# A change to a kernel

A Trainium2 kernel in raw Bass. Each change is traced through the code before it is run; then its result is given, and at the end why.

## The inputs

From the reference program:

~~~python
kernel_name = 'mk_gnn_preln_d2_gnn_r8_6b447d'
~~~

The reference program's inputs, by name, type and shape:

~~~text
x: float32 [1250, 512]
src: int32 [40000]
dst: int32 [40000]
edge_type_32: int32 [40000]
edge_weight1: float32 [40000, 1]
L0_gnn_bases: float32 [8, 512, 512]
L0_gnn_w_comp: float32 [32, 8]
L0_gnn_h_bias: float32 [512]
L1_gnn_W: float32 [512, 512]
L1_gnn_b: float32 [512]
~~~

## The kernel

This version passes the check below. Parts that the changes do not touch are left out, as marked.

~~~python
import concourse.bass as bass
from concourse import mybir
from contextlib import ExitStack
import math
def gnn_kernel(nc, x, src, dst, etype, ew, bases, w_comp, h_bias, W1, b1, out):
    f32, bf16, f16 = mybir.dt.float32, mybir.dt.bfloat16, mybir.dt.float16
    i32, u32, u16 = mybir.dt.int32, mybir.dt.uint32, mybir.dt.uint16
    ALU = mybir.AluOpType
    ACT = mybir.ActivationFunctionType
    AX = mybir.AxisListType
    P = 128
    N, D = x.shape
    E = src.shape[0]
    R, NB = w_comp.shape
    FT = D // P
    NT = -(-N // P)
    XROWS = [min(P, N - P * i) for i in range(NT)]
    EP, EC = 125, E // 125
# ... lines 19 to 25 left out
    TN = 64
    HA = NT // 2
    NTI = 2 * NT
# ... lines 29 to 31 left out
    TORDER = [t for p in PORDER for t in sorted(PAIR[p])]
    TROWS = [min(TN, N - TN * t) for t in range(NTI)]
# ... lines 34 to 45 left out
    SLOTS = [-(-int(E * share(i) + 2.0 * math.sqrt(E * share(i) * (1 - share(i)))) // P) for i in TORDER]
    WIN = [min(TN, 3 + math.ceil(1.2 * P * 2 * math.sqrt(N * min(TN * (i + 1), N)) / E)) for i in TORDER]
    S0 = [sum(SLOTS[:r]) for r in range(NTI)]
    SL = sum(SLOTS)
    LAST = [S0[r] + SLOTS[r] - 1 for r in range(NTI)]
# ... lines 51 to 57 left out
    BQ = 4
    BATCHES = [(s, min(BQ, S0[r] + SLOTS[r] - s), r) for r in range(NTI) for s in range(S0[r], S0[r] + SLOTS[r], BQ)]
    BATCH_AT = [n for n, (s, k, r) in enumerate(BATCHES) for _ in range(k)]
    SRING = 3
    WPACK, WBITS, WLOAD = 4, 6, 6
    assert TN <= 1 << WBITS
    VB = 8
    VN = SLP // VB
    NVAL = -(-SL // VB)
    VEARLY = 3
    SLV = NVAL * VB
    rec_d = nc.dram_tensor("edge_records", [E + P, 4], f32, kind="Internal").ap()
    tab0_d = nc.dram_tensor("rows_layer0", [N, ROW], f16, kind="Internal").ap()
    xbase_d = nc.dram_tensor("x_base", [N, D], f32, kind="Internal").ap()
# ... lines 72 to 74 left out
    with ctx:
        def sb(name, shape, dt):
            return ctx.enter_context(nc.sbuf_tensor(name, shape, dt))
        def sem(name):
            return ctx.enter_context(nc.semaphore(name))
        room_b = sb("room_b", [P, (NB + 2) * FT * D], f32)
        base_in = room_b[:, :].rearrange("p (n f o) -> p n f o", f=FT, o=D)
# ... lines 82 to 92 left out
        b1_t = sb("b1_t", [P, D], f32)
        hb_t = sb("hb_t", [P, D], f32)
# ... lines 95 to 102 left out
        wtT = sb("wtT", [P, SLV], f32)
        typ16 = sb("typ16", [P, C0, P], bf16)
# ... lines 105 to 108 left out
        oh_ad = sb("oh_ad", [P, SRING, BQ, HA * WMAX], bf16)
        oh_t = sb("oh_t", [P, 2, VB // 4, P], bf16)
        val_f = sb("val_f", [P, 2, VB, NB], f32)
# ... lines 112 to 117 stand in the diff
        ones_b = ones[:, :].bitcast(bf16).rearrange("p (c k) -> p c k", k=2)[:, :, 1]
        iota_n = sb("iota_n", [P, HA * WMAX + 1], f32)[:, :]
        assert HA * WMAX >= TN
        slot_row = sb("slot_row", [P, P], bf16)
        row_of = sb("row_of", [P, P // 4], bf16)
        band = sb("band", [P, VB // 4, P], bf16)
        masks = sb("masks", [P, 2, BQ, WMAX], bf16)
        column = sb("column", [P, 4], f32)
        part_f, zeros, eps_t, eps0_t = (column[:, k:k + 1] for k in range(4))
# ... lines 127 to 134 left out
        SQ_EW, SQ_WC, SQ_W, SQ_B, SQ_BASE, NSQ = 0, 1, 2, 3, 4, 4 + NB
        sq = sb("sq", [P, NSQ], f32)
# ... lines 137 to 139 left out
        SC_V, SC_W, SC_U, SC_BASE, NSC = range(5)
# ... lines 141 to 144 left out
        scale, unscale = scale_i[:, :].bitcast(f32), unscale_i[:, :].bitcast(f32)
        unscale_x = sb("unscale_x", [P, 1], f32)
        def carve(words, at=0):
            state = [at]
            def take(dt, n):
                a = state[0]
                state[0] += n if dt in (f32, i32, u32) else -(-n // 2)
                assert state[0] <= words.shape[1], (state[0], words.shape)
                return words[:, a:state[0]].bitcast(dt)
            return take
# ... lines 155 to 160 stand in the diff
        oh_lt = take_c(bf16, NTI * EC)[0:EP, :].rearrange("p (r c) -> p r c", c=EC)
        past = take_c(f32, 4)
        t_i = take_z(i32, EC)[0:EP, :]
        ga = take_z(bf16, EC)[0:EP, :]
        iota_i = take_z(i32, P)
        blk_c = take_z(i32, P)
        part_i = take_z(i32, 1)
        blk_i = take_z(i32, 1)
        ident_fac = take_z(bf16, 2 * P).rearrange("p (s c) -> p s c", s=2)
        blk, wc, wbm = take_z(f32, 1), take_z(f32, NB), take_z(f32, 4)
        wblk = take_z(f32, 4 * NB).rearrange("p (t b) -> p t b", b=NB)
# ... lines 172 to 178 left out
        iota_f = take_w(f32, P)
        take_h = carve(x1_t[:, :, :].rearrange("p k d -> p (k d)"))
        e_src, e_dst, e_typ = (take_h(i32, EC)[0:EP, :] for _ in range(3))
        e_wt = carve(h_t[:, :])(f32, EC)[0:EP, :]
        take_h3 = carve(hT_t[:, :, :, :].rearrange("p s f n -> p (s f n)").bitcast(f32))
        e_nxt = take_h3(i32, EC)[0:EP, :]
        viol_s = take_h3(f32, 1)[0:EP, :]
        b_row = sel[:, :, :, :].rearrange("p r k c -> p (r k c)")[0:1, 0:D]
        squares = val[:, :, :].rearrange("p t b -> p (t b)")
        junk = squares[:, SLV * NB - FT * D // 2:].bitcast(bf16)
# ... lines 189 to 192 left out
        viol = take_g(f32, EC)[0:EP, :]
# ... lines 194 to 201 left out
        assert NSAME + SL + 1 < 2 * SLP
        win_c = carve(c_i[:, :, :].rearrange("p k c -> p (k c)"))(f32, SLV)
# ... lines 204 to 210 stand in the diff
        PBANK = [(PB, PB2)[q % 2] for q in range(NT)]
        def table_of(i):
            return table_z[0:XROWS[i], i, :, :] if i < TZ else table_c[0:XROWS[i], i - TZ, :, :]
# ... lines 214 to 239 stand in the diff
            def edge_units(s):
# ... lines 241 to 303 left out
        for q in range(NT):
            at = ends[q] + (0 if any(p == q + 1 for p, _, _ in PROD[ends[q]]) else 1)
            gap = 7 if at < SL - 14 else 1
            STEPS[at].append(("x1", q))
            if q + 1 < NT:
                STEPS[min(at + gap, SL + NV - 3)].append(("turn", q))
                STEPS[min(at + 2 * gap, SL + NV - 2)].append(("proj", q))
        for q in range(NT - 1):
# ... lines 312 to 320 stand in the diff
        s_iota = sem("s_iota")
        s_fill = sem("s_fill")
        s_edst = sem("s_edst")
        s_enxt = sem("s_enxt")
        s_edges = sem("s_edges")
        s_wc = sem("s_wc")
        s_brow = sem("s_brow")
# ... lines 328 to 333 stand in the diff
        s_ident_fac = sem("s_ident_fac")
        s_rec = sem("s_rec")
        s_rec_out = sem("s_rec_out")
        s_xbase = sem("s_xbase")
# ... lines 338 to 343 left out
        s_tr = sem("s_tr")
# ... lines 345 to 349 left out
        s_cols = sem("s_cols")
        s_sq0 = sem("s_sq0")
        s_zero_sq = sem("s_zero_sq")
        s_sqt = [sem("s_sqt0"), sem("s_sqt1")]
        s_sqd = [sem("s_sqd0"), sem("s_sqd1")]
# ... lines 355 to 360 stand in the diff
        s_nmr0 = sem("s_nmr0")
# ... lines 362 to 365 left out
        s_types = sem("s_types")
        s_oht = sem("s_oht")
        s_look = sem("s_look")
        s_band = sem("s_band")
# ... lines 370 to 372 left out
        s_val = sem("s_val")
# ... lines 374 to 386 left out
        s_sqb = sem("s_sqb")
# ... lines 388 to 436 left out
        def shared_free(eng, use):
            n = SHARED.index(use)
            kind, k = SHARED[n - 1] if n else ("first", 0)
            if kind == "types":
                eng.wait_ge(s_oht, k + 1)
            elif kind == "look":
                eng.wait_ge(s_vsum, k + 1)
            elif kind == "turn":
                eng.wait_ge(s_hlo, k + 1)
            elif kind == "proj":
                eng.wait_ge(s_ub, k + 1)
            elif kind == "wt":
                eng.wait_ge(s_wlo, k + 1)
            elif kind == "largest":
                eng.wait_ge(s_sqd[1], 1)
            else:
                eng.wait_ge(s_sqread, 1 if kind == "first" else 2)
# ... lines 454 to 485 left out
        def _(sp):
            for lo, hi in ECUT:
                sp.dma_start(e_dst[lo:hi, :], dst.rearrange("(p c) -> p c", p=EP)[lo:hi, :]).then_inc(s_edst, 16)
            for lo, hi in ECUT:
# ... lines 490 to 495 stand in the diff
            for lo, hi, side in ((0, HA, 0), (HA, NT - 1, 1)):
# ... lines 497 to 508 stand in the diff
                sp.dma_start(tab0_d[P * i:P * i + XROWS[i], 0:2 * D],
# ... lines 510 to 522 stand in the diff
                        sp.dma_start(x_row[p:p + n, :], x[d:d + n, :]).then_inc(s_any_out, 16)
                    sp.wait_ge(s_any_out, 32 * (2 * i + 1))
                    sp.wait_ge(s_any_fin, i + 1)
                    for d, n, p in halves(i):
                        sp.dma_start(xbase_d[d:d + n, :], any_x[p:p + n, i, :]).then_inc(s_any_out, 16)
# ... lines 528 to 532 left out
            def load_x(q):
# ... lines 534 to 541 stand in the diff
                sp.wait_ge(s_x1, q + 1)
# ... lines 543 to 618 left out
        def _(act):
# ... lines 620 to 629 left out
            for t in range(4):
                act.dma_start(wc[R * t:R * (t + 1), :], w_comp[:, :]).then_inc(s_wc, 16)
            act.dma_start(b_row, b1.rearrange("(p d) -> p d", p=1)).then_inc(s_brow, 16)
            act.wait_ge(s_edst, 32)
            a.copy(rec[:, :, 1], e_dst).then_inc(s_rec, 1)
# ... lines 635 to 640 left out
            act.dma_start(rec_d[E:E + P, :], past).then_inc(s_rec_out, 16)
# ... lines 642 to 651 stand in the diff
            for i in range(NT):
                r = XROWS[i]
                a.activation(x_in[0:r, i, :], x_in[0:r, i, :], ACT.Relu, bias=nmr[0:r, i:i + 1],
                             scale=rstd[0:r, i:i + 1]).then_inc(s_h0, 1)
# ... lines 656 to 658 left out
            def val_hi(v):
                act.wait_ge(s_valf, v + 1)
                a.copy(val_parts[:, VB * v:VB * (v + 1), :, 1], val_f[:, v % 2, :, :]).then_inc(s_valhi, 1)
# ... lines 662 to 681 stand in the diff
                with act.Fori(0, EC) as j:
# ... lines 683 to 690 left out
                act.wait_ge(s_any_xi, 1)
# ... lines 692 to 700 stand in the diff
                    act.wait_ge(s_blo, NB)
                act.wait_ge(s_used, LAST[r] + 1)
                for f in range(FT):
                    a.activation(zt[q % 2][:, 0, f, :, TN * h:TN * (h + 1)], zbank(f), ACT.Copy, scale=ZDOWN).then_inc(s_hi, 1)
# ... lines 705 to 708 left out
            def split_base(n):
# ... lines 710 to 713 left out
                a.activation(base_hl[:, n, 0, :, :], base_in[:, n + 2, :, :], ACT.Copy,
                             scale=scale[:, SC_BASE:SC_BASE + 1]).then_inc(s_bhi, 1)
# ... lines 716 to 718 left out
            def normalise(q):
# ... lines 720 to 725 left out
                a.activation(h_t[0:r, :], x1_t[0:r, q % 2, :], ACT.Relu, bias=nmr[0:r, q:q + 1],
                             scale=rstd[0:r, q:q + 1]).then_inc(s_h1, 1)
            def turned(q):
# ... lines 729 to 732 left out
                a.copy(hT_t[:, 0, :, 0:r], PS[:, MB, :].rearrange("p (f n) -> p f n", f=FT)[:, :, 0:r]).then_inc(s_hhi, 1)
            def scaled_u(q):
# ... lines 735 to 740 left out
                a.activation(u_part(i, 0)[0:r, :], u_t[0:r, i, :], ACT.Copy, scale=dis_up[0:r, i:i + 1]).then_inc(s_uhi, 1)
            for s in range(VEND):
                for kind, k in STEPS[s]:
                    if kind == "flush":
# ... lines 745 to 752 stand in the diff
                        split_w(k)
                    elif kind == "x1":
# ... lines 755 to 771 left out
        def _(dve):
            v = nc.vector
            chain = [0]
            def link(ins):
                ins.then_inc(s_link, 1)
                chain[0] += 1
                dve.wait_ge(s_link, chain[0])
# ... lines 779 to 802 left out
            for c in range(C0):
                last = v.tensor_scalar(v3[:, c:c + 1], part_f[:, :], float(P * c), None, ALU.add)
# ... lines 805 to 811 left out
            def moments0(i):
                r = XROWS[i]
                dve.wait_ge(s_xin[i], 16)
                link(v.bn_stats(stats[0:r, :], x_in[0:r, i, :]))
# ... lines 816 to 821 stand in the diff
            v.tensor_copy(d_v[:, 0:1], a_v[:, 0:1])
            link(v.tensor_tensor(d_v[:, 1:NTI], a_v[:, 1:NTI], a_v[:, 0:NTI - 1], ALU.subtract))
            link(v.tensor_tensor(prod, steps, d_v.unsqueeze(1).to_broadcast([P, C0, NTI]), ALU.mult))
# ... lines 825 to 829 left out
                moments0(i)
# ... lines 831 to 843 stand in the diff
            link(v.tensor_scalar(bw_f, win_p, -1.0, float(TN), ALU.mult, ALU.add))
# ... lines 845 to 847 left out
            for c in range(C0):
                v.tensor_scalar(padr[:, c, :, 1], padr[:, c, :, 1], bw_f[:, c:c + 1], None, ALU.subtract).then_inc(s_loc, 1)
            for c in range(C0):
                v.tensor_copy(typ16[:, c, :], padr[:, c, :, 2]).then_inc(s_loc, 1)
            def low(i):
                dve.wait_ge(s_h0hi, i + 1)
                t = table_of(i)
                v.tensor_tensor(t[:, 1, :], x_in[0:XROWS[i], i, :], t[:, 0, :], ALU.subtract).then_inc(s_h0lo, 1)
            def columns_max(n):
                dve.wait_ge(s_sqt[n], 1)
                link(v.tensor_reduce(sq_max[0:NSQ, :], PS[0:NSQ, MB, 0:P], AX.X, ALU.max))
                v.tensor_scalar(sq_diag[0:NSQ, :], ident[0:NSQ, 0:NSQ], sq_max[0:NSQ, :], None, ALU.mult).then_inc(s_sqd[n], 1)
            def columns_read(n):
# ... lines 861 to 883 stand in the diff
            v.tensor_tensor(same[:, 0:NSAME], row_f[:, REP:SL], row_f[:, 0:NSAME], ALU.is_equal)
            low(3)
            dve.wait_ge(s_tr, 1)
# ... lines 887 to 889 left out
            v.tensor_scalar(have, have, -float(E) / P, None, ALU.add).then_inc(s_have, 1)
            low(4)
            low(5)
            dve.wait_ge(s_tr, 2)
            v.tensor_copy(srcs[:, :], PS[:, 2, 0:SLV]).then_inc(s_srcs, 1)
# ... lines 895 to 899 left out
            link(v.tensor_tensor(hops[:, 0:SL], begin[:, 1:SL + 1], gap_max, ALU.subtract))
            link(v.tensor_tensor(hops[:, 0:SL], hops[:, 0:SL], begin[:, 0:SL], ALU.is_gt))
# ... lines 902 to 918 stand in the diff
                link(v.tensor_scalar(he, bd.bitcast(i32), 23, None, ALU.logical_shift_right))
                link(v.tensor_scalar(he, he, 3.0, None, ALU.add))
                link(v.tensor_scalar(he, he, 1, None, ALU.logical_shift_right))
                v.tensor_scalar(sc, he, -1.0, 127.0 + 79.0, ALU.mult, ALU.add)
                link(v.tensor_scalar(us, he, 127.0 - 79.0, None, ALU.add))
                v.tensor_scalar(sc, sc, 23, None, ALU.logical_shift_left)
                link(v.tensor_scalar(us, us, 23, None, ALU.logical_shift_left))
            HH = 1.001 * D
            dve.wait_ge(s_okmm, 1)
            link(v.tensor_scalar(ok3, PS[:, 0, 0:3], 0.0, None, ALU.is_equal))
            link(v.tensor_reduce(ok, ok3, AX.X, ALU.min))
# ... lines 930 to 945 stand in the diff
                    dve.wait_ge(s_look, k - 1)
                v.tensor_scalar(oh_t[:, k % 2, :, :].rearrange("p j e -> p (j e)"), PS[:, MB, 0:VB // 4 * P], rel[:, :], None,
                                ALU.is_equal).then_inc(s_oht, 1)
                if k + 1 < NVAL:
                    slots_band(k + 1)
            def values_full(k):
                dve.wait_ge(s_look, k + 1)
                if k >= 2:
                    dve.wait_ge(s_val, k - 1)
                v.reduce_sum(val_f[:, k % 2, :, :].rearrange("p (j t) b -> p j (t b)", t=4),
                             PS[:, MB, 0:3 * VB * NB].rearrange("p (j s c) -> p j c s", s=3, c=4 * NB), AX.X).then_inc(s_vsum, 1)
                dve.wait_ge(s_vsum, k + 1)
                v.tensor_tensor(val_f[:, k % 2, :, :], val_f[:, k % 2, :, :],
                                wtT[:, VB * k:VB * (k + 1)].unsqueeze(2).to_broadcast([P, VB, NB]),
                                ALU.mult).then_inc(s_valf, 1)
            def values_low(k):
                hi, lo = (val_parts[:, VB * k:VB * (k + 1), :, s] for s in (1, 0))
                dve.wait_ge(s_valhi, k + 1)
                v.tensor_tensor(lo, val_f[:, k % 2, :, :], hi, ALU.subtract).then_inc(s_val, 1)
            def codes(lo, hi):
                at = slice(lo, hi)
                link(v.tensor_scalar(tile_s[:, at], srcs[:, at], P.bit_length() - 1, None, ALU.logical_shift_right))
                link(v.tensor_copy(tile_f[:, at], tile_s[:, at]))
                link(v.tensor_scalar(tile_s[:, at], srcs[:, at], TN.bit_length() - 1, 1, ALU.logical_shift_right, ALU.bitwise_and))
                v.tensor_copy(side_f[:, at], tile_s[:, at])
                link(v.tensor_scalar(code_f[:, at], tile_f[:, at], HA - 0.5, -float(HA), ALU.is_gt, ALU.mult))
                link(v.scalar_tensor_tensor(tile_f[:, at], tile_f[:, at], -float(HA // 2), code_f[:, at], ALU.add, ALU.add))
                link(v.tensor_scalar(side_f[:, at], side_f[:, at], -2.0, 1.0, ALU.mult, ALU.add))
                link(v.tensor_tensor(tile_f[:, at], tile_f[:, at], side_f[:, at], ALU.mult))
                link(v.scalar_tensor_tensor(tile_f[:, at], tile_f[:, at], float(HA // 2), win_c[:, at], ALU.add, ALU.mult))
                link(v.tensor_tensor(code_f[:, at], tile_f[:, at], dloc_f[:, at], ALU.add))
                link(v.tensor_scalar(valid[:, at], valid[:, at], ok, None, ALU.mult))
                v.scalar_tensor_tensor(dloc[:, at], dloc_f[:, at], 1.0, valid[:, at], ALU.add, ALU.mult)
                v.scalar_tensor_tensor(code[:, at], code_f[:, at], 1.0, valid[:, at], ALU.add, ALU.mult).then_inc(s_cols, 1)
            def select(n):
                s, k, r = BATCHES[n]
                w = WIN[r]
                there = n % SRING
                if n >= SRING:
                    before = BATCHES[n - SRING]
                    dve.wait_ge(s_used, before[0] + before[1])
                mask = masks[:, n % 2, 0:k, 0:w]
                if n >= 2:
                    dve.wait_ge(s_sel, n - 1)
                v.tensor_tensor(mask, iota_n[:, 0:w].unsqueeze(1).to_broadcast([P, k, w]),
                                dloc[:, s:s + k].unsqueeze(2).to_broadcast([P, k, w]), ALU.is_equal).then_inc(s_mask, 1)
                v.tensor_tensor(oh_ad[:, there, 0:k, 0:HA * w],
                                iota_n[:, 0:HA * w].unsqueeze(1).to_broadcast([P, k, HA * w]),
                                code[:, s:s + k].unsqueeze(2).to_broadcast([P, k, HA * w]), ALU.is_equal)
                dve.wait_ge(s_mask, n + 1)
# ... lines 996 to 1032 stand in the diff
                with dve.Fori(0, EC) as j:
                    def column(t):
# ... lines 1035 to 1038 left out
                    v.tensor_copy(any_dstf, column(e_dst)).then_inc(s_any_v, 1)
# ... lines 1040 to 1043 left out
                    v.tensor_tensor(any_h, gath[0:EP, 0, 0:D], gath[0:EP, 0, D:2 * D], ALU.add).then_inc(s_any_v, 1)
                    for i in range(NT):
                        for h, t in enumerate(PAIR[i]):
                            there, k = slice(TN * h, TN * (h + 1)), COL[i] // P
                            v.tensor_scalar(any_s[:, i, there], iota_f[0:EP, 0:TN], float(TN * t), any_srcf, ALU.add, ALU.is_equal)
                            last = v.tensor_scalar(any_d[:, k, there], iota_f[0:EP, 0:TN], float(TN * t), any_dstf, ALU.add,
# ... lines 1050 to 1071 left out
                for i in range(NT):
                    r = ROWS[i]
                    dve.wait_ge(s_any_out, 32 * (2 * i + 1))
                    v.tensor_tensor(any_x[0:r, i, :], x_row[0:r, :], any_x[0:r, i, :], ALU.add).then_inc(s_any_fin, 1)
                for i in range(NT):
                    if i:
                        dve.wait_ge(s_any_out, 64 * NT + 32 * i)
                    v.tensor_copy(any_stage, any_c[:, i, :]).then_inc(s_any_fin, 1)
                    dve.wait_ge(s_any_out, 64 * NT + 32 * i + 16)
# ... lines 1081 to 1086 stand in the diff
                    hi, lo = (zt[q % 2][:, s, f, :, TN * h:TN * (h + 1)] for s in range(2))
                    dve.wait_ge(s_hi, FT * r + f + 1)
                    v.scalar_tensor_tensor(lo, zbank(f), ZDOWN, hi, ALU.mult, ALU.subtract).then_inc(s_lo, 1)
# ... lines 1090 to 1095 left out
            def own(r):
# ... lines 1097 to 1100 left out
                at = TN * (i % 2)
# ... lines 1102 to 1158 left out
            def degrees():
# ... lines 1160 to 1164 left out
                v.tensor_scalar(deg_p[:, :], deg[:, :], unscale[:, SC_U:SC_U + 1], None, ALU.mult).then_inc(s_dis, 1)
                dve.wait_ge(s_dis, 1)
            def scaled_u(q):
                i = PORDER[q]
                r = ROWS[i]
# ... lines 1170 to 1177 stand in the diff
                    sent += 1
                for kind, k in STEPS[s]:
# ... lines 1180 to 1183 left out
                    elif kind == "types":
                        one_hot_types(k)
# ... lines 1186 to 1191 stand in the diff
                        scales()
                    elif kind == "bsplit":
# ... lines 1194 to 1217 left out
        def _(pe):
            mm, tr = nc.tensor.matmul, nc.tensor.transpose
            pe.wait_ge(s_ohlt, NTI)
            pe.wait_ge(s_ident, 1)
            for j in range(EC // 20):
                last = mm(PS[:, 0, 0:NTI * 20], ones_b[0:EP, :], oh_lt[:, :, 20 * j:20 * (j + 1)], start=(j == 0),
                          stop=(j == EC // 20 - 1))
            last.then_inc(s_cntmm, 1)
            def columns_of(n):
                tr(PS[0:NSQ, MB, 0:P], sq[:, :], ident[:, :]).then_inc(s_sqt[n], 1)
# ... lines 1228 to 1234 stand in the diff
                mm(PS[0:1, CB, P * c:P * (c + 1)], w_f[:, c:c + 1], ident[:, :], start=True, stop=True)
                last = mm(PS[0:1, PB, P * c:P * (c + 1)], low_f[:, c:c + 1], ident[:, :], start=True, stop=True)
            last.then_inc(s_slotmm, 1)
            for bank, field in ((1, 1), (2, 0), (3, 3)):
                for c in range(C0):
                    last = tr(PS[:, bank, P * c:P * (c + 1)], padr[:, c, :, field], ident[:, :])
                last.then_inc(s_tr, 1)
            largest(0)
            pe.wait_ge(s_have, 2)
# ... lines 1244 to 1265 stand in the diff
                for n in range(NB):
                    pe.wait_ge(s_bin[n], 16)
                with pe.Fori(0, EC) as j:
                    for h in range(2):
# ... lines 1270 to 1274 left out
                        for f in range(FT):
                            last = mm(PS[:, f, :], any_h[:, P * f:P * (f + 1)], any_sel.rearrange("p b n -> p (b n)"),
# ... lines 1277 to 1292 left out
                    for i in range(NT):
# ... lines 1294 to 1296 left out
                        for k in range(3):
                            n = min(D, N - D * k)
                            last = mm(PS[:, k, 0:n], any_s[:, i, :], any_d.rearrange("p a d -> p (a d)")[:, D * k:D * k + n],
                                      start=True, stop=True)
                        last.then_inc(s_any_c, 1)
                    pe.wait_ge(s_any_xa, j * NT + NT)
                    pe.nop(nofuse=True)
# ... lines 1304 to 1309 stand in the diff
                k = min(WLOAD, LAST[TILE_AT[s]] // WPACK + 1 - lo)
# ... lines 1311 to 1363 left out
            def turn(q):
# ... lines 1365 to 1367 left out
                for f in range(FT):
                    last = tr(PS[:, MB, P * f:P * f + r], h_t[0:r, P * f:P * (f + 1)], ident[0:r, 0:r])
                last.then_inc(s_htr, 1)
            def project(q):
# ... lines 1372 to 1376 left out
                for f in range(FT):
                    for s, t in ((0, 0), (0, 1), (1, 0)):
                        last = mm(PS[0:r, MB, :], hT_t[:, s, f, 0:r], w1t[:, t, f, :],
                                  start=(f == s == t == 0), stop=(f == FT - 1 and s == 1))
# ... lines 1381 to 1386 stand in the diff
            slot_windows(0)
            wide = []
            for s in range(VEND):
# ... lines 1390 to 1392 left out
                for kind, k in STEPS[s]:
                    if kind == "types":
                        types(k)
                    elif kind == "look":
# ... lines 1397 to 1405 stand in the diff
                    elif kind == "turn":
# ... lines 1407 to 1461 left out
def kernel(**inputs):
# ... lines 1463 to 1468 left out
    for name in _INS:
        a = _np.ascontiguousarray(inputs[name])
        arrays[f"in_{name}_dram"] = a
        args.append(nc.dram_tensor(f"in_{name}_dram", a.shape, _mybir.dt.from_np(a.dtype), kind="ExternalInput").ap())
    shape = inputs["x"].shape
    args.append(nc.dram_tensor("out_0_dram", shape, _mybir.dt.float32, kind="ExternalOutput").ap())
# ... lines 1475 to 1477 left out
~~~

## The check

Each version is built for the chip and then run in the instruction-level simulator with its race detector on. The run must end, and the outputs must be finite and agree with the reference within bounds. A version can fail by a data race, a semaphore race, a deadlock, NaN or inf, wrong values, a read of memory that it has not written, or a refusal by the build. The simulator fills memory that was never written with NaN and refuses most reads of bytes that still belong to an earlier tile. The race detector takes semaphore waits and drains, with what follows from them, as order. Queue order serves between TensorE's matmuls and transposes, except in the row-tile case below; on another engine it does not order a compute instruction's write after an earlier compute instruction's read, whatever the distance. It also counts as data races, when nothing orders them, two engines on one PSUM bank and 32-partition quadrant, reads included; two matmuls from different row tiles of one tiling mode into one bank and quadrant; and two Pool instructions in which different Q7 cores both read or both write the same 16 partitions, the cores being counted from each operand's start partition. A wait on an engine's compute instruction covers its earlier compute instructions. Most reads of SBUF or PSUM bytes last written under another tensor's name are refused, padding included.

## Change 1, to the kernel above

~~~diff
--- before.py
+++ after.py
@@ -112,6 +112,7 @@
         c_i = sb("c_i", [P, 2, HA * TN], i32)
         wparts = sb("wparts", [P, 3, 4 * NB], bf16)
         rel = sb("rel", [P, 1], f32)
+        ok = sb("ok", [P, 1], f32)[:, :]
         ident = sb("ident", [P, P], f32)
         ident_b = ident[:, :].bitcast(bf16).rearrange("p (c k) -> p c k", k=2)[:, :, 1]
         ones = sb("ones", [P, P], f32)
@@ -155,6 +156,7 @@
         take_z, take_u, take_c = carve(zt_words[0]), carve(u_t[:, :, :].rearrange("p t d -> p (t d)")), carve(room_c[:, :])
         x_in = take_u(f32, NT * D).rearrange("p (t d) -> p t d", d=D)
         w_in = u_t[:, 0:FT, :]
+        w_early = room_b[:, FT * D:2 * FT * D].rearrange("p (c i) -> p c i", c=FT)
         TZ = 5
         table_z = take_z(f16, TZ * 2 * D).rearrange("p (t s d) -> p t s d", s=2, d=D)
         table_c = take_c(f16, (NT - TZ) * 2 * D).rearrange("p (t s d) -> p t s d", s=2, d=D)
@@ -204,7 +206,6 @@
         dloc_f, valid = carve(hb_t[:, :])(f32, SLV), carve(b1_t[:, :])(f32, SLV)
         code_f = take_z(f32, SLV)
         have, ok3 = take_z(f32, 1), take_z(f32, 3)
-        ok = take_z(f32, 1)
         pack_f = take_z(f32, SLP // WPACK)[0:1, :]
         PS = ctx.enter_context(nc.psum_tensor("PS", [P, 8, D], f32))
         CB, PB, MB, PB2 = 4, 5, 6, 7
@@ -214,26 +215,30 @@
         def zbank(f):
             return PS[:, f, :].rearrange("p (b n) -> p b n", n=TN)
         NV = 20
-        BEARLY = 5
+        BEARLY = 4
         STEPS = [[] for _ in range(SL + NV)]
         PROD = [[] for _ in range(SL + NV)]
         NM = 3 * NB * FT
-        SQ_SETUP, SC_AT, BS_AT, WT_AT = BEARLY, 7, 10, 38
+        SQ_SETUP, SC_AT, WT_AT = BEARLY, 9, 54
+        BS_AT = [13, 15, 17, 19, 26, 28, 30, 33]
+        SQ_AT = {4: 0, 5: 1, 6: 3, 7: 6}
+        CFIRST, CODES_AT = VEARLY * VB, 4
         for r in range(NTI):
             STEPS[LAST[r]].append(("flush", r))
             STEPS[LAST[r] + (3 if r + 1 < NTI else 1)].append(("own", r))
         for n in range(NB):
-            STEPS[BS_AT + 3 * n].append(("bsplit", n))
+            STEPS[BS_AT[n]].append(("bsplit", n))
         for n in range(SQ_SETUP, NB):
-            STEPS[n - SQ_SETUP].append(("sqb", n))
-        STEPS[NB - SQ_SETUP].append(("sqw", 0))
+            STEPS[SQ_AT[n]].append(("sqb", n))
+        STEPS[CODES_AT].append(("codes", 0))
         STEPS[SC_AT].append(("largest", 0))
         STEPS[SC_AT + 1].append(("scale", 0))
         for f in range(FT):
             STEPS[WT_AT + f].append(("wt", f))
-        for v in range(VEARLY, NVAL):
-            STEPS[VB * v - 23].append(("types", v))
-            STEPS[VB * v - 18].append(("look", v))
+        for v in range(1, NVAL):
+            at = max(VB * v - 23, 3 * (v - 1))
+            STEPS[at].append(("types", v))
+            STEPS[max(VB * v - 18, at + 2)].append(("look", v))
         STEPS[SL + 1].append(("deg", 0))
         def place_products():
             GATHER, LAND, FREE, READY, RESERVE, FIRST = 5.8, 12.0, 14.0, 15.0, 14, 26
@@ -312,9 +317,7 @@
             done = [s for s, ss in enumerate(STEPS) if ("proj", q) in ss][0]
             STEPS[max(SL + 2 + q // 3, done)].append(("usplit", q))
         VEND = max(s for s, ss in enumerate(STEPS) if ss or PROD[s]) + 1
-        SHARED = []
-        for v in range(VEARLY):
-            SHARED += [("types", v), ("look", v)]
+        SHARED = [("types", 0), ("look", 0)]
         for ss in STEPS:
             SHARED += [k for k in ss if k[0] in ("types", "look", "turn", "proj", "wt", "largest", "scale")]
         SHARED += [("turn", NT - 1), ("proj", NT - 1)]
@@ -328,6 +331,7 @@
         s_xin = [sem(f"s_xin{i}") for i in range(NT)]
         s_bin = [sem(f"s_bin{n}") for n in range(NB)]
         s_win = sem("s_win")
+        s_win2 = sem("s_win2")
         s_bias = sem("s_bias")
         s_link = sem("s_link")
         s_ident = sem("s_ident")
@@ -355,6 +359,8 @@
         s_sqall = [sem("s_sqall0"), sem("s_sqall1")]
         s_sqread = sem("s_sqread")
         s_scaled = sem("s_scaled")
+        s_scale_v = sem("s_scale_v")
+        s_wtT = sem("s_wtT")
         s_wparts = sem("s_wparts")
         s_stat0 = sem("s_stat0")
         s_sd0 = sem("s_sd0")
@@ -490,6 +496,7 @@
                 sp.dma_start(e_typ[lo:hi, :], etype.rearrange("(p c) -> p c", p=EP)[lo:hi, :]).then_inc(s_edges, 16)
             for i in range(NT):
                 sp.dma_start(x_in[0:XROWS[i], i, :], x[P * i:P * i + XROWS[i], :]).then_inc(s_xin[i], 16)
+            sp.dma_start(w_early, W1.rearrange("(c p) i -> p c i", p=P)).then_inc(s_win, 16)
             def load_base(n):
                 sp.dma_start(base_in[:, n + 2, :, :], bases[n, :, :].rearrange("(f p) o -> p f o", p=P)).then_inc(s_bin[n], 16)
             sp.wait_ge(s_ident_fac, 4)
@@ -497,12 +504,8 @@
                 sp.dma_start(tab0_d[P * lo:P * hi, 2 * D:ROW].rearrange("(t p) c -> p t c", p=P).bitcast(bf16),
                              ident_fac[:, side, :].unsqueeze(1).to_broadcast([P, hi - lo, P])).then_inc(s_tab0, 16)
             sp.dma_start(tab0_d[P * (NT - 1):N, 2 * D:ROW].bitcast(bf16), ident_fac[0:XROWS[NT - 1], 1, :]).then_inc(s_tab0, 16)
-            for i in range(NT):
-                sp.wait_ge(s_xin[i], 16)
-                sp.dma_start(xbase_d[P * i:P * i + XROWS[i], :], x_in[0:XROWS[i], i, :]).then_inc(s_xbase, 16)
-            load_base(0)
             sp.wait_ge(s_padr, 16 * C0)
-            for n in range(1, BEARLY):
+            for n in range(BEARLY):
                 load_base(n)
             for i in range(NT):
                 sp.wait_ge(s_h0lo, i + 1)
@@ -510,13 +513,11 @@
                              table_of(i).rearrange("p s d -> p (s d)")).then_inc(s_tab0, 16)
             for n in range(BEARLY, NB):
                 load_base(n)
-            sp.wait_ge(s_cols, 2)
-            sp.dma_start(hb_t[:, :], h_bias.rearrange("(p d) -> p d", p=1).to_broadcast([P, D])).then_inc(s_bias, 16)
-            sp.dma_start(b1_t[:, :], b1.rearrange("(p d) -> p d", p=1).to_broadcast([P, D])).then_inc(s_bias, 16)
+            sp.dma_start(xbase_d[:, :], x[:, :]).then_inc(s_xbase, 16)
             sp.wait_ge(s_flag, 1)
             any_order = sp.value_load(flag[0:1, 0:1], min_val=0, max_val=1)
             with sp.If(any_order > 0):
-                sp.wait_ge(s_xbase, 16 * NT)
+                sp.wait_ge(s_xbase, 16)
                 sp.wait_ge(s_any_xi, 1)
                 for i in range(NT):
                     for d, n, p in halves(i):
@@ -534,8 +535,11 @@
                 for d, n, p in halves(PORDER[q]):
                     sp.dma_start(x1_t[p:p + n, q % 2, :], xbase_d[d:d + n, :]).then_inc(s_xb[q % 2], 16)
             sp.wait_ge(s_tab0, 16 * (NT + 3))
-            sp.dma_start(w_in, W1.rearrange("(c p) i -> p c i", p=P)).then_inc(s_win, 16)
-            sp.wait_ge(s_xbase, 16 * NT)
+            sp.dma_start(w_in, W1.rearrange("(c p) i -> p c i", p=P)).then_inc(s_win2, 16)
+            sp.wait_ge(s_cols, 2)
+            sp.dma_start(hb_t[:, :], h_bias.rearrange("(p d) -> p d", p=1).to_broadcast([P, D])).then_inc(s_bias, 16)
+            sp.dma_start(b1_t[:, :], b1.rearrange("(p d) -> p d", p=1).to_broadcast([P, D])).then_inc(s_bias, 16)
+            sp.wait_ge(s_xbase, 16)
             load_x(0)
             load_x(1)
             for q in range(NT - 1):
@@ -642,10 +646,12 @@
             act.wait_ge(s_zero_sq, 1)
             act.wait_ge(s_brow, 16)
             a.activation(squares[0:1, 0:D], b_row, ACT.Square, accum_out=sq[0:1, SQ_B:SQ_B + 1]).then_inc(s_sq0, 1)
+            act.wait_ge(s_win, 16)
+            a.activation(junk, w_early.rearrange("p c i -> p (c i)"), ACT.Square,
+                         accum_out=sq[:, SQ_W:SQ_W + 1]).then_inc(s_sq0, 1)
             act.wait_ge(s_stat0, 1)
             a.activation(rstd[:, :], mv[:, :, 1], ACT.Sqrt, bias=eps0_t[:, :], scale=HUP ** -2).then_inc(s_sd0, 1)
             act.wait_ge(s_nmr0, 1)
-            act.wait_ge(s_xbase, 16 * NT)
             def high(i):
                 act.wait_ge(s_h0, i + 1)
                 a.copy(table_of(i)[:, 0, :], x_in[0:XROWS[i], i, :]).then_inc(s_h0hi, 1)
@@ -662,20 +668,17 @@
             def clear(bank, done):
                 a.copy(PS[:, bank, :], zeros[:, 0:1].to_broadcast([P, D])).then_inc(done, 1)
             def squares_of(n):
-                if n < NB:
-                    act.wait_ge(s_bin[n], 16)
-                    t, k = base_in[:, n + 2, :, :].rearrange("p f o -> p (f o)"), SQ_BASE + n
-                else:
-                    act.wait_ge(s_win, 16)
-                    t, k = w_in.rearrange("p c i -> p (c i)"), SQ_W
+                act.wait_ge(s_bin[n], 16)
                 if n:
                     act.wait_ge(s_sqb, n)
-                a.activation(junk, t, ACT.Square, accum_out=sq[:, k:k + 1]).then_inc(s_sqb, 1)
+                a.activation(junk, base_in[:, n + 2, :, :].rearrange("p f o -> p (f o)"), ACT.Square,
+                             accum_out=sq[:, SQ_BASE + n:SQ_BASE + n + 1]).then_inc(s_sqb, 1)
             act.wait_ge(s_sqt[0], 1)
             for n in range(SQ_SETUP):
                 squares_of(n)
-            for v in range(VEARLY):
-                val_hi(v)
+            act.wait_ge(s_scale_v, 1)
+            act.wait_ge(s_tr, 3)
+            a.activation(wtT[:, :], PS[:, 3, 0:SLV], ACT.Copy, scale=scale[:, SC_V:SC_V + 1]).then_inc(s_wtT, 1)
             act.wait_ge(s_flag, 1)
             any_order = act.value_load(flag[0:1, 0:1], min_val=0, max_val=1)
             with act.If(any_order > 0):
@@ -692,9 +695,12 @@
                 for bank in range(FT + 1):
                     clear(bank, s_any_zero)
                 act.wait_ge(s_any_out, 96 * NT)
+            val_hi(0)
             def flush(r):
                 i, q, h = TORDER[r], r // 2, TORDER[r] % 2
                 n, at = TROWS[i], tile_col(i)
+                if r == 0:
+                    act.wait_ge(s_cols, 2)
                 if r % 2 == 0 and q >= 2:
                     act.wait_ge(s_prod, q - 1)
                 if r == 2:
@@ -745,8 +751,8 @@
                         flush(k)
                     elif kind == "look":
                         val_hi(k)
-                    elif kind in ("sqb", "sqw"):
-                        squares_of(k if kind == "sqb" else NB)
+                    elif kind == "sqb":
+                        squares_of(k)
                     elif kind == "bsplit":
                         split_base(k)
                     elif kind == "wt":
@@ -816,6 +822,20 @@
                 link(v.bn_aggr(mv[0:r, i, :], stats[0:r, :]))
             moments0(0)
             moments0(1)
+            link(v.tensor_scalar(blk_i, part_i, R.bit_length() - 1, None, ALU.logical_shift_right))
+            link(v.tensor_copy(blk, blk_i))
+            dve.wait_ge(s_wc, 64)
+            link(v.scalar_tensor_tensor(rel[:, :], blk, -float(R), part_f[:, :], ALU.mult, ALU.add))
+            link(v.tensor_scalar(wbm, iota_f[:, 0:4], blk, None, ALU.is_equal))
+            link(v.tensor_tensor(wblk, wc.unsqueeze(1).to_broadcast([P, 4, NB]),
+                                 wbm.unsqueeze(2).to_broadcast([P, 4, NB]), ALU.mult))
+            for s in range(3):
+                part = wparts[:, s, :].rearrange("p (t b) -> p t b", b=NB)
+                if s < 2:
+                    link(v.tensor_copy(part, wblk))
+                    link(v.tensor_tensor(wblk, wblk, part, ALU.subtract))
+                else:
+                    v.tensor_copy(part, wblk).then_inc(s_wparts, 1)
             dve.wait_ge(s_cntmm, 1)
             link(v.reduce_sum(cnt_v, PS[:, 0, 0:NTI * 20].rearrange("p (r c) -> p r c", c=20), AX.X))
             link(v.scalar_tensor_tensor(a_v, start_v, -float(P), cnt_v, ALU.mult, ALU.add))
@@ -831,13 +851,24 @@
             v.memset(stats[:, :], 0.0).then_inc(s_stat0, 1)
             dve.wait_ge(s_edges, 96)
             v.tensor_reduce(sq[0:EP, SQ_EW:SQ_EW + 1], e_wt, AX.X, ALU.max, apply_absolute_value=True)
-            dve.wait_ge(s_wc, 64)
             v.tensor_reduce(sq[:, SQ_WC:SQ_WC + 1], wc, AX.X, ALU.max, apply_absolute_value=True).then_inc(s_sq0, 1)
             dve.wait_ge(s_sd0, 1)
             link(v.reciprocal(rstd[:, :], rstd[:, :]))
             v.scalar_tensor_tensor(nmr[:, :], mv[:, :, 0], -1.0, rstd[:, :], ALU.mult, ALU.mult).then_inc(s_nmr0, 1)
-            link(v.tensor_scalar(blk_i, part_i, R.bit_length() - 1, None, ALU.logical_shift_right))
-            link(v.tensor_copy(blk, blk_i))
+            def slots_band(k):
+                if k:
+                    dve.wait_ge(s_types, k)
+                at = 2 * k % (P // 4)
+                v.tensor_tensor(band[:, :, :], slot_row[:, :].unsqueeze(1).to_broadcast([P, VB // 4, P]),
+                                row_of[:, at:at + VB // 4].unsqueeze(2).to_broadcast([P, VB // 4, P]), ALU.is_equal).then_inc(s_band, 1)
+            link(v.tensor_scalar(blk_c, iota_i, R.bit_length() - 1, None, ALU.logical_shift_right))
+            v.tensor_copy(slot_row[:, :], blk_c)
+            link(v.scalar_tensor_tensor(row_of[:, :], iota_f[:, 0:P // 4], -4.0, part_f[:, :].to_broadcast([P, P // 4]),
+                                        ALU.mult, ALU.add))
+            slots_band(0)
+            dve.wait_ge(s_enxt, 48)
+            link(v.tensor_tensor(viol, e_dst, e_nxt, ALU.is_gt))
+            v.reduce_sum(viol_s, viol, AX.X)
             dve.wait_ge(s_padr, 16 * C0)
             v.tensor_copy(low_f, padr[:, :, 0, 1])
             link(v.tensor_tensor(w_f, padr[:, :, 0, 1], base_p, ALU.subtract))
@@ -861,23 +892,9 @@
                 dve.wait_ge(s_sqall[n], 1)
                 v.tensor_copy(sq_all[:, :], PS[:, MB, 0:NSQ]).then_inc(s_sqread, 1)
                 dve.wait_ge(s_sqread, n + 1)
-            def slots_band(k):
-                if k:
-                    dve.wait_ge(s_types, k)
-                at = 2 * k % (P // 4)
-                v.tensor_tensor(band[:, :, :], slot_row[:, :].unsqueeze(1).to_broadcast([P, VB // 4, P]),
-                                row_of[:, at:at + VB // 4].unsqueeze(2).to_broadcast([P, VB // 4, P]), ALU.is_equal).then_inc(s_band, 1)
             low(0)
-            link(v.tensor_scalar(blk_c, iota_i, R.bit_length() - 1, None, ALU.logical_shift_right))
-            v.tensor_copy(slot_row[:, :], blk_c)
-            link(v.scalar_tensor_tensor(row_of[:, :], iota_f[:, 0:P // 4], -4.0, part_f[:, :].to_broadcast([P, P // 4]),
-                                        ALU.mult, ALU.add))
-            slots_band(0)
             low(1)
             columns_max(0)
-            dve.wait_ge(s_enxt, 48)
-            link(v.tensor_tensor(viol, e_dst, e_nxt, ALU.is_gt))
-            v.reduce_sum(viol_s, viol, AX.X)
             dve.wait_ge(s_slotmm, 1)
             low(2)
             link(v.tensor_copy(row_f, PS[0:1, PB, 0:SLP]))
@@ -902,17 +919,6 @@
             v.reduce_sum(bad, same[:, 0:NSAME + SL + 1], AX.X).then_inc(s_have, 1)
             for i in range(8, NT):
                 low(i)
-            link(v.scalar_tensor_tensor(rel[:, :], blk, -float(R), part_f[:, :], ALU.mult, ALU.add))
-            link(v.tensor_scalar(wbm, iota_f[:, 0:4], blk, None, ALU.is_equal))
-            link(v.tensor_tensor(wblk, wc.unsqueeze(1).to_broadcast([P, 4, NB]),
-                                 wbm.unsqueeze(2).to_broadcast([P, 4, NB]), ALU.mult))
-            for s in range(3):
-                part = wparts[:, s, :].rearrange("p (t b) -> p t b", b=NB)
-                if s < 2:
-                    link(v.tensor_copy(part, wblk))
-                    link(v.tensor_tensor(wblk, wblk, part, ALU.subtract))
-                else:
-                    v.tensor_copy(part, wblk).then_inc(s_wparts, 1)
             def powers(lo, hi):
                 bd, he, sc, us = (t[:, lo:hi] for t in (bound, half_e, scale_i, unscale_i))
                 link(v.tensor_scalar(bd, bd, 1e-36, 1e36, ALU.max, ALU.min))
@@ -930,16 +936,14 @@
             v.tensor_scalar(flag[0:1, :], ok[0:1, :], -1.0, 1.0, ALU.mult, ALU.add).then_inc(s_flag, 1)
             columns_read(0)
             link(v.tensor_scalar(sq_max[:, :], sq_all[:, SQ_EW:SQ_EW + 1], sq_all[:, SQ_WC:SQ_WC + 1], None, ALU.mult))
-            dve.wait_ge(s_tr, 3)
-            v.tensor_copy(wtT[:, :], PS[:, 3, 0:SLV])
             link(v.tensor_tensor(bound[:, SC_V:SC_V + 1], sq_max[:, :], sq_max[:, :], ALU.mult))
+            powers(SC_V, SC_V + 1)
+            v.tensor_copy(unscale_x[:, :], unscale[:, SC_V:SC_V + 1]).then_inc(s_scale_v, 1)
             begins = PS[0:1, CB, 0:SLP].rearrange("p (g k) -> p g k", k=WPACK)
             link(v.tensor_copy(pack_f, begins[:, :, WPACK - 1]))
             for k in reversed(range(WPACK - 1)):
                 there = pack_f if k else slots[0:1, :]
                 link(v.scalar_tensor_tensor(there, pack_f, float(1 << WBITS), begins[:, :, k], ALU.mult, ALU.add))
-            powers(SC_V, SC_V + 1)
-            link(v.tensor_scalar(wtT[:, :], wtT[:, :], scale[:, SC_V:SC_V + 1], None, ALU.mult))
             def one_hot_types(k):
                 dve.wait_ge(s_types, k + 1)
                 if k >= 2:
@@ -996,37 +1000,12 @@
                 v.tensor_tensor(sel[:, there, 0:k, 0:NB * w].rearrange("p k (b d) -> p k b d", b=NB),
                                 mask.unsqueeze(2).to_broadcast([P, k, NB, w]),
                                 val[:, s:s + k, :].unsqueeze(3).to_broadcast([P, k, NB, w]), ALU.mult).then_inc(s_sel, 1)
-            CFIRST = 2 * VB
-            assert sum(BATCHES[SRING - 1][0:2]) <= CFIRST
-            one_hot_types(0)
-            codes(0, CFIRST)
-            values_full(0)
-            one_hot_types(1)
-            values_low(0)
-            dve.wait_ge(s_cols, 1)
-            sent = 0
-            while sum(BATCHES[sent][0:2]) <= VB:
-                dve.wait_ge(s_val, 1)
-                select(sent)
-                sent += 1
-            values_full(1)
-            one_hot_types(2)
-            values_low(1)
-            while sent < SRING:
-                dve.wait_ge(s_val, 2)
-                select(sent)
-                sent += 1
-            values_full(2)
-            codes(CFIRST, SLV)
-            values_low(2)
-            dve.wait_ge(s_cols, 2)
             dve.wait_ge(s_flag, 1)
             any_order = dve.value_load(flag[0:1, 0:1], min_val=0, max_val=1)
             with dve.If(any_order > 0):
                 for h in range(2):
                     v.tensor_scalar(any_own[:, h:h + 1], part_f[:, :], 1.0 - TN * h, None, ALU.add)
                 dve.wait_ge(s_tab0, 16 * (NT + 3))
-                dve.wait_ge(s_val, VEARLY)
                 v.memset(any_c, 0)
                 v.memset(any_x[:, :, :], 0.0).then_inc(s_any_m, 1)
                 dve.wait_ge(s_any_m, 1)
@@ -1081,6 +1060,17 @@
                     dve.wait_ge(s_any_fin, NT + 2 * i + 1)
                     v.tensor_tensor(any_stage, any_c[:, i, :], any_stage, ALU.subtract).then_inc(s_any_fin, 1)
                 dve.wait_ge(s_any_out, 96 * NT)
+            one_hot_types(0)
+            codes(0, CFIRST)
+            dve.wait_ge(s_wtT, 1)
+            values_full(0)
+            values_low(0)
+            dve.wait_ge(s_cols, 1)
+            dve.wait_ge(s_val, 1)
+            sent = 0
+            while sum(BATCHES[sent][0:2]) <= VB:
+                select(sent)
+                sent += 1
             def flush(r):
                 i, q, h = TORDER[r], r // 2, TORDER[r] % 2
                 for f in range(FT):
@@ -1170,8 +1160,9 @@
                 dve.wait_ge(s_uhi, q + 1)
                 v.scalar_tensor_tensor(u_part(i, 1)[0:r, :], u_t[0:r, i, :], dis_up[0:r, i:i + 1], u_part(i, 0)[0:r, :],
                                        ALU.mult, ALU.subtract).then_inc(s_uev, 1)
+            looked, coded = 1, CFIRST
             for s in range(VEND):
-                while (sent < len(BATCHES) and BATCHES[sent][0] <= s + 8
+                while (sent < len(BATCHES) and BATCHES[sent][0] <= s + 8 and sum(BATCHES[sent][0:2]) <= min(VB * looked, coded)
                        and (sent < SRING or sum(BATCHES[sent - SRING][0:2]) - 1 <= s)):
                     dve.wait_ge(s_val, min(NVAL, (BATCHES[sent][0] + BATCHES[sent][1] - 1) // VB + 1))
                     select(sent)
@@ -1186,6 +1177,11 @@
                     elif kind == "look":
                         values_full(k)
                         values_low(k)
+                        looked = k + 1
+                    elif kind == "codes":
+                        codes(CFIRST, SLV)
+                        dve.wait_ge(s_cols, 2)
+                        coded = SLV
                     elif kind == "largest":
                         columns_max(1)
                     elif kind == "scale":
@@ -1228,7 +1224,7 @@
             def largest(n):
                 pe.wait_ge(s_sqd[n], 1)
                 mm(PS[:, MB, 0:NSQ], ones[0:NSQ, :], sq_diag[0:NSQ, :], start=True, stop=True).then_inc(s_sqall[n], 1)
-            pe.wait_ge(s_sq0, 2)
+            pe.wait_ge(s_sq0, 3)
             columns_of(0)
             pe.wait_ge(s_loc, 2 * C0)
             for c in range(C0):
@@ -1244,22 +1240,6 @@
             mm(PS[:, 0, 0:1], ones[:, :], have, start=True, stop=True)
             mm(PS[:, 0, 1:2], ones[0:EP, :], viol_s, start=True, stop=True)
             mm(PS[:, 0, 2:3], ones[0:1, :], bad, start=True, stop=True).then_inc(s_okmm, 1)
-            def types(k):
-                shared_free(pe, ("types", k))
-                pe.wait_ge(s_band, k + 1)
-                for j in range(VB // 4):
-                    last = mm(PS[:, MB, P * j:P * (j + 1)], band[:, j, :], typ16[:, VB * k // P, :], start=True, stop=True)
-                last.then_inc(s_types, 1)
-            def look(k):
-                shared_free(pe, ("look", k))
-                for j in range(VB // 4):
-                    last = mm(PS[:, MB, 12 * NB * j:12 * NB * (j + 1)], oh_t[:, k % 2, j, :],
-                              wparts[:, :, :].rearrange("p s c -> p (s c)"), start=True, stop=True)
-                last.then_inc(s_look, 1)
-            pe.wait_ge(s_wparts, 1)
-            for k in range(VEARLY):
-                types(k)
-                look(k)
             pe.wait_ge(s_flag, 1)
             any_order = pe.value_load(flag[0:1, 0:1], min_val=0, max_val=1)
             with pe.If(any_order > 0):
@@ -1304,6 +1284,21 @@
                     pe.wait_ge(s_any_ca, j * NT + NT)
                     pe.nop(nofuse=True)
                 pe.wait_ge(s_any_zero, FT + 1)
+            def types(k):
+                shared_free(pe, ("types", k))
+                pe.wait_ge(s_band, k + 1)
+                for j in range(VB // 4):
+                    last = mm(PS[:, MB, P * j:P * (j + 1)], band[:, j, :], typ16[:, VB * k // P, :], start=True, stop=True)
+                last.then_inc(s_types, 1)
+            def look(k):
+                shared_free(pe, ("look", k))
+                for j in range(VB // 4):
+                    last = mm(PS[:, MB, 12 * NB * j:12 * NB * (j + 1)], oh_t[:, k % 2, j, :],
+                              wparts[:, :, :].rearrange("p s c -> p (s c)"), start=True, stop=True)
+                last.then_inc(s_look, 1)
+            pe.wait_ge(s_wparts, 1)
+            types(0)
+            look(0)
             window = {}
             def slot_windows(s):
                 lo = s // WPACK
@@ -1381,6 +1376,8 @@
                 last.then_inc(s_u, 1)
             def turn_w(f):
                 shared_free(pe, ("wt", f))
+                if f == 0:
+                    pe.wait_ge(s_win2, 16)
                 for c in range(FT):
                     last = tr(PS[:, MB, P * c:P * (c + 1)], w_in[:, c, P * f:P * (f + 1)], ident[:, :])
                 last.then_inc(s_wtr, 1)
@@ -1397,9 +1394,10 @@
                         look(k)
                     elif kind == "largest":
                         shared_free(pe, ("largest", 0))
-                        pe.wait_ge(s_sqb, NB + 1)
+                        pe.wait_ge(s_sqb, NB)
                         columns_of(1)
                     elif kind == "scale":
+                        shared_free(pe, ("scale", 0))
                         largest(1)
                     elif kind == "wt":
                         turn_w(k)
~~~

### Trace

1. Hunks, in order.
- `ok` moves from `take_z` to its own tensor. `w_early` views `room_b` words `FT*D` to `2*FT*D`.
- `BEARLY` becomes 4. The `bsplit`, `sqb`, `wt`, `types` and `look` steps are re-laid, and `codes` becomes a step.
- `SHARED` starts with only types 0 and look 0.
- `s_win2`, `s_scale_v` and `s_wtT` are new.
- SP: W1 is loaded early into `w_early` and later into `w_in`. One DRAM copy fills `xbase_d`. `load_base(0)` follows `s_padr`. The bias loads come later.
- ACT: W1 squares come early, the `s_xbase` wait goes, and ACT writes `wtT` from bank 3. `flush(0)` waits `s_cols` 2.
- DVE: the `wparts`, `slot_row` and `viol` blocks move earlier. Value preparation follows the fallback branch. `select` is gated by `looked` and `coded`.
- PE: waits `s_sq0` 3. Only types 0 and look 0 come before the loop. `scale` calls `shared_free`.

2. Does `s_sq0` reach 3? ACT adds one for `b_row` and one for `w_early`, and DVE adds one on the `SQ_WC` reduction. PE waits for all three, so their order does not matter. ACT's W1 square waits `s_win` 16, from an SP load with no wait of its own. `columns_of(0)` reads all of `sq`, and ACT's next write to `sq` follows `act.wait_ge(s_sqt[0], 1)`. Closed.

3. Can `w_early` overlap live bytes? Bases load into slots 2 to 9 of `room_b`, and `w_early` is slot 1. If `base_hl` lies there, its first write is at step 13, after `s_scaled`, which lies behind `s_sqt`, itself behind the W1 square. The other early tenants of `room_b` are in left-out lines; nothing printed places one in slot 1.

4. Does `junk` damage `val`? It takes the last `FT*D//2` = 1024 words, which with `NB` = 8 is 128 slots. The old order ran `val_hi(0..2)` on slots 0 to 23 before squares 5 to 7, so a passing base needs `SLV` at least 152. The new squares end at step 6, with `val_hi(1)` at step 2, `val_hi(2)` at step 5 and `val_hi(3)` at step 8. Only slots 0 to 23 are written before the last square. Closed.

5. Does dropping `act.wait_ge(s_xbase, 16 * NT)` race? That wait kept the in-place Relu on `x_in` behind DMAs reading `x_in`. The new copy is `xbase_d[:, :]` from `x[:, :]`, so nothing of that kind reads `x_in`. One DMA gives 16, and the printed waits ask for 16. The Trainium skill's DMA page says the full 16 means all data has landed. `w_in` overwrites `x_in` after `s_tab0`, whose table stores each follow `s_h0lo`; `low` is the last reader. Closed.

6. The `wtT` path. DVE runs `powers(SC_V, SC_V + 1)`. Its last link, on `us`, covers the preceding shift of `sc`. The copy to `unscale_x` then raises `s_scale_v`. ACT waits for it and for `s_tr` 3, then reads bank 3 with a pointer scale. That is a legal PSUM read by ACT. DVE waits `s_wtT` 1 before `values_full(0)`. The PSUM page forbids two engines on one bank and quadrant; with the fallback branch not taken, PE next writes bank 3 as `zbank(3)` in the slot loop, which needs `s_sel`, raised after `values_full(0)`. Ordered there.

7. Bank `MB` with the new steps. `types` v = 1, 2, 3, 4, 5 lands on 0, 3, 6, 9, 17, and `look` on 2, 5, 8, 14, 22. At step 9 the list holds `largest` first, then types 4; `scale` is at 10. The sharing order is look 3, largest, types 4, scale, look 4. `largest` waits `s_vsum` 4. Types 4 waits `s_sqd[1]`, raised after DVE has read the transpose. `scale` now waits `s_oht` 5 through `shared_free(pe, ("scale", 0))`, and look 4 waits `s_sqread` 2. DVE runs the same order. `s_band` 5 comes from `one_hot_types(3)` at step 6. No conflict.

8. Does `s_sqb` reach `NB` by step 9? Squares 0 to 3 precede the loop, and 4 to 7 run at steps 0, 1, 3 and 6. Each raises one, giving 8. Base 4 loads after the tables, which need no slot step. Closed.

9. Does `select` starve PE? The prelude sends batches within 8 slots: 0-3 and 4-7 if the first tile is long. Step 3 has `looked` = 2, so batches ending at 12 and 16 pass, the latter waiting `s_used` 4. PE's slots 0 to 3 need batch 0 only; its look 1 at step 2 needs DVE's step 0. Step 4 runs `codes(24, SLV)`. Step 8 needs slot 8, already sent. Later `look` v comes at 8v-18, ten steps or more ahead of its slots. No cycle appears.

10. Late `codes` against reuse. `code_f` lies in `zt_words[0]`: ACT's `flush(0)` waits `s_cols` 2. `dloc_f` and `valid` lie in `hb_t` and `b1_t`: SP waits `s_cols` 2 before both loads. Could `flush(0)` precede step 4 and hang? That needs `LAST[0]` below 4; with over 300 slots (40000 edges at 128 a slot) over 20 tiles, that is unlikely. `win_c` lies in `c_i`, whose other writers are in left-out lines.

11. `flush` holds a wait `s_blo` `NB`, and the last split moves from step 31 to 33. The flush it guards appears to be at r = 2 and must already exceed 31; the first three tiles likely leave room. `wt` at 54 to 57 must precede the first `proj`, which follows the first pair's last slot, its products and two gaps of 7. Probably clear; the exact steps are left out.

12. Moved DVE blocks. `wparts` waits `s_wc` 64 before `wc` is read and links each dependent step; `part_f` already feeds `v3`. PE waits `s_wparts`. `viol` waits `s_enxt` 48. `slots` is completed before `one_hot_types(0)`, whose `s_oht` PE awaits in `look(0)` before `slot_windows(0)`. `turn_w` waits `s_win2` 16 before `w_in`. The fallback branch loses `s_val` waits, but values now start after it.

13. Weighing. No printed line gives a certain fault. The riskiest new access is ACT's read of bank 3 into `wtT`, closed, with the fallback branch not taken, by `s_scale_v`, `s_tr` 3 and `dve.wait_ge(s_wtT, 1)`. What remains open is the unseen tenants of `room_b` and the step numbers for `flush` and `proj`; a hang or race there is possible but not shown. The forecast is a pass.

Verdict before the run: it passes the check (chance of passing: 73 in 100).

### Result

The version passed the check.

## Why change 1 passed

A near version failed with a data race:

~~~text
PsumBankConflict: PSUM bank conflict (core 0): PE WRITE(PS) and the earlier DVE READ(PS) both use PSUM bank 6, partitions 0-31, and nothing orders them: the earlier instruction is DVE instruction #214 and engine PE is only synchronized with DVE instructions through #213.
[cut]
~~~

From that version to this one:

~~~diff
--- before.py
+++ after.py
@@ -221,5 +221,5 @@
         NM = 3 * NB * FT
         SQ_SETUP, SC_AT, WT_AT = BEARLY, 9, 54
-        BS_AT = [14, 17, 20, 26, 29, 33, 40, 44]
+        BS_AT = [13, 15, 17, 19, 26, 28, 30, 33]
         SQ_AT = {4: 0, 5: 1, 6: 3, 7: 6}
         CFIRST, CODES_AT = VEARLY * VB, 4
@@ -1398,4 +1398,5 @@
                         columns_of(1)
                     elif kind == "scale":
+                        shared_free(pe, ("scale", 0))
                         largest(1)
                     elif kind == "wt":
~~~

The tightest place is bank 6, `MB`, at step 10. `types` 4 now falls at max(32-23, 9) = 9, after `largest` in that step's list, and `scale` follows at 10. So `SHARED` runs look 3, largest, types 4, scale, look 4. PE's `types(4)` fills `MB`; DVE's `one_hot_types(4)` reads it and raises `s_oht` to 5. `largest(1)` then writes `PS[:, MB, 0:NSQ]`, and its own `pe.wait_ge(s_sqd[n], 1)` was met before that DVE read. `shared_free(pe, ("scale", 0))` finds `("types", 4)` before it and waits `s_oht` 5.

The near version lacks that call. It also has other `BS_AT` steps, but the first is 14, after `scale` at 10, so they do not bear on this pair. Its message names a PE write after DVE read #214 on bank 6, with PE synchronized only through #213; the pair is `largest(1)` and the `one_hot_types(4)` read: the furthest of PE's printed waits on DVE before that write, `s_sqd[1]`, covers DVE only up to the instruction just before that read. In the kernel before the change, `scale` came at 8 and types 4 at 9, so nothing stood between `largest` and `scale`, and `s_sqd[1]` was enough.

The deciding rule is the checker's, stated in the message: two engines on one PSUM bank and quadrant need order. The Trainium skill's PSUM page agrees that a TensorE write against a VectorE read collides on the chip. A chip run was not run.

The trace in hindsight. Step 7 decided it: it recounted the steps, set out the sharing order with types 4 between largest and scale, and named the wait for `s_oht` 5. Step 9 is false in part: "Step 3 has `looked` = 2, so batches ending at 12 and 16 pass". With its own four-slot batches, `BATCHES[sent][0] <= s + 8` gives a limit of 11 at step 3, so the batch starting at 12 waits for step 4. Order is unharmed. Step 10's bound "below 4" is one too low: `("flush", 0)` is appended to its step before `("codes", 0)`, so a `LAST[0]` of exactly 4 would also put the flush first. Steps 3, 10 and 11 rested partly on left-out lines or guesses: tenants of `room_b` and `c_i`, `LAST[0]`, the flush and `proj` steps. The pass settles those for this input in the simulator only.

To carry over. When a schedule change lets another user of a shared PSUM bank fall between two steps that used to be adjacent, check that the later writer waits for the new user's reader, not only for its old partner.
